# A change to a kernel

A Trainium2 kernel in raw Bass. Each change is traced through the code before it is run; then its result is given, and at the end why.

## The inputs

The reference program's inputs, by name, type and shape:

~~~text
x: float32 [8192, 128]
adj: int32 [8192, 8192]
L0_gnn_W: float32 [128, 128]
L0_gnn_a: float32 [256, 1]
L1_gnn_W: float32 [128, 128]
L1_gnn_a: float32 [64, 1]
L1_gnn_gamma: float32 [128]
L1_gnn_beta: float32 [128]
L2_gnn_W: float32 [128, 128]
L2_gnn_b: float32 [128]
L3_gnn_W_w: float32 [128, 128]
L3_gnn_W_b: float32 [128]
L3_gnn_a: float32 [256, 1]
~~~

## The kernel

This version passes the check below. Parts that the changes do not touch are left out, as marked.

~~~python
# ... lines 1 to 6 stand in the diff
I32 = mybir.dt.int32
U8 = mybir.dt.uint8
U16 = mybir.dt.uint16
ALU = mybir.AluOpType
ACT = mybir.ActivationFunctionType
AX = mybir.AxisListType
RMAX = bass.bass_isa.ReduceOp.max
P = 128
BW = 2048
BANK = 512
SLOTS = 4
QR = 4
CAP = 80.0
EPS = 1e-5
CODE_SCALE = 40.0
CODE_BIAS = 0.4054651 - CODE_SCALE
BIT_GT0 = 5
# ... lines 24 to 41 stand in the diff
    NT = N // P
    NB = N // BW
    BT = BW // P
    NQ = NT // SLOTS
    TURNS = NQ // QR
    BK = BW // BANK
    NG = -(-BT // GT)
    with ExitStack() as ctx:
        def sb(name, shape, dt):
            return ctx.enter_context(nc.sbuf_tensor(name, shape, dt))
        def sem(name):
            return ctx.enter_context(nc.semaphore(name))
        code_dram = nc.dram_tensor("code_dram", [NB * NT, P, BW], U8, kind="Internal").ap()
# ... lines 55 to 63 stand in the diff
        code_f8 = code[:, :, :].bitcast(F8)
        quads = adj_sb[:, :, :].rearrange("p s w -> p (s w)")
        quad_u8 = quads.bitcast(U8).rearrange("p (c s w) -> p c s w", c=QR, s=SLOTS)
        mask_u16 = prob[:, :, :].rearrange("p s w -> p (s w)").bitcast(U16).rearrange(
            "p (m s h w) -> p m s h w", m=MR, s=SLOTS, h=2)
        mask = prob[:, :, :].rearrange("p s w -> p (s w)").bitcast(F16).rearrange(
            "p (m s w) -> p m s w", m=MR, s=SLOTS)
        quad_u16 = quads.bitcast(U16).rearrange("p (c s w) -> p c s w", c=QR, s=SLOTS)
        sums_t = sb("sums_t", [P, BW], F32)
        res = sb("res", [P, BT, D], F32)
# ... lines 74 to 80 stand in the diff
        inv_n = sb("inv_n", [P, P], F32)
# ... lines 82 to 91 left out
        b3_col = sb("b3_col", [P, 1], F32)
# ... lines 93 to 118 stand in the diff
        x_loaded = sem("x_loaded")
        x_t_in = [sem(f"x_t_in{n}") for n in range(4)]
# ... lines 121 to 126 stand in the diff
        s0_ready = sem("s0_ready")
        s0_used = sem("s0_used")
# ... lines 129 to 134 stand in the diff
        def of(layer, name):
            key = f"l{layer}_{name}"
            if key not in named:
                named[key] = sem(key)
            return named[key]
        LAYERS = (0, 1, 2, 3)
# ... lines 141 to 180 stand in the diff
            for dst, src in ((w_raw[:, 0, :], w0), (w_tr[0], w0_t), (w_raw[:, 1, :], w1), (w_raw[:, 2, :], w2_t),
# ... lines 182 to 191 left out
            for k in range(SLOTS):
                sp.dma_start(adj_sb[:, k, :], adj[k]).then_inc(adj_in[k], 16)
            with sp.Fori(1, NB * NQ) as q:
                for k in range(SLOTS):
# ... lines 196 to 209 stand in the diff
                            sp.wait_ge(of(layer, "prob_ready"), (turn - 1) * (QR * SLOTS) + (c + 1) * SLOTS)
                        else:
                            sp.wait_ge(of(layer, "mask_ready"), (turn - 1) * QR + (c + 1))
# ... lines 213 to 229 left out
        def _(act):
            def exps(layer):
                al = ATTENTION[layer]
# ... lines 233 to 253 stand in the diff
                nc.scalar.activation(xs[:, k, 1:D], src[:, j, 1:D], ACT.Identity, scale=v_nat[:, j],
                                     bias=v_mean[:, j]).then_inc(of(layer, "xs_ready"), 1)
                nc.scalar.copy(xs[:, k, 0:1], v_nat[:, j]).then_inc(of(layer, "xs_ready"), 1)
            def take_sums(layer, ib):
# ... lines 258 to 264 stand in the diff
            def pieces(layer, ib):
# ... lines 266 to 286 left out
                def put_result():
# ... lines 288 to 292 left out
                    nc.scalar.copy(x_cur[:, bass.ds(ib * BT, BT), :], res[:, :, :]).then_inc(of(layer, "x_stored"), 1)
                    for g in range(BK):
# ... lines 295 to 300 stand in the diff
                    late[f"deviations_{n}a"] = lambda n=n: deviations(n, upper)
# ... lines 302 to 309 stand in the diff
                for k in range(SLOTS):
                    step = ib * NT + q * SLOTS + k
                    j = bass.ds(q * SLOTS + k, 1)
                    if layer == 0:
                        act.wait_ge(adj_in[k], (ib * NQ + q) * 16 + 16)
                        act.wait_ge(code_stored[k], (ib * NQ + q) * 16 + 16)
                    stationary(layer, j, k, step + 1)
                    if layer == 0:
                        nc.scalar.activation(code_f8[:, k, :].rearrange("p (a h) -> p h a", h=2),
                                             adj_sb[:, k, :].rearrange("p (h a) -> p h a", h=2), ACT.Exp,
                                             scale=CODE_SCALE, bias=code_bias[:, 0:1], saturate=False)\
                            .then_inc(adj_coded, 1)
# ... lines 322 to 327 stand in the diff
                        take_sums(layer, ib - 1)
                    late[k]()
# ... lines 330 to 356 stand in the diff
                        piece()
            act.wait_ge(out_stored, 16 * NB + 16)
        @block.vector
        def _(dve):
            count = [0]
            def link(ins):
                count[0] += 1
                ins.then_inc(dve_chain, 1)
                dve.wait_ge(dve_chain, count[0])
            def prepare_weights():
# ... lines 367 to 380 left out
                link(nc.vector.tensor_scalar(proj[1][:, 0:D], epi[0][:, 0:D], 1.0 / SPLIT, None, ALU.mult))
                link(nc.vector.tensor_scalar(proj[2][:, 0:D], epi[0][:, D:2 * D], 1.0 / SPLIT, None, ALU.mult))
# ... lines 383 to 392 stand in the diff
                    nc.vector.tensor_copy(s_nat[:, ib * BT:(ib + 1) * BT, :], SNAT).then_inc(s0_used, 1)
            def add_h(n):
                if n == 0:
                    dve.wait_ge(x_loaded, 16)
                dve.wait_ge(h_ready, n + 1)
                nc.vector.tensor_tensor(x_cur[:, 4 * n:4 * n + 4, :], epi[n % EB][:, :].rearrange("p (t d) -> p t d", d=D),
                                        x_in[:, 4 * n:4 * n + 4, :], ALU.add).then_inc(h_used, 1)
            def sum_x(ib):
                nc.vector.tensor_reduce(x_part[:, ib, :], x_in[:, ib * BT:(ib + 1) * BT, :].rearrange("p t d -> p d t"),
                                        AX.X, ALU.add).then_inc(of(0, "sum_ready"), 1)
            def mean_copy(layer):
# ... lines 404 to 408 left out
                if layer == 3:
                    ins = nc.vector.tensor_tensor(mean_b[:, :], MEAN, b3_b[:, :], ALU.add)
                else:
# ... lines 412 to 451 stand in the diff
                norms = LAYER_NORMS[layer]
# ... lines 453 to 458 left out
                def residual(groups):
# ... lines 460 to 478 left out
                    for g in groups:
                        for t in range(g * GT, min(g * GT + GT, BT)):
# ... lines 481 to 484 left out
                            else:
                                ins = nc.vector.scalar_tensor_tensor(
# ... lines 487 to 499 stand in the diff
                def scales(n):
                    dve.wait_ge(of(layer, "std_ready"), ib * norms + (n + 1))
                    tie(nc.vector.reciprocal(stat[:, 3, :], stat[:, 2, :]))
                    nc.vector.tensor_tensor(stat[:, 4, :], stat[:, 3, :], stat[:, 0, :], ALU.mult)\
                        .then_inc(of(layer, "scales_ready"), 1)
# ... lines 505 to 511 left out
                def finish():
                    if layer + 1 in MEAN_ROWS:
                        dve.wait_ge(of(layer, "x_stored"), ib + 2)
# ... lines 515 to 533 stand in the diff
                for pair in range(0, SLOTS, 2):
# ... lines 535 to 540 stand in the diff
                    for k in range(pair, pair + 2):
# ... lines 542 to 547 left out
            def codes_in(layer, ib, turn, c):
                dve.wait_ge(of(layer, f"code_in{c}"), (ib * TURNS + turn) * 16 + 16)
# ... lines 550 to 564 stand in the diff
                nc.vector.tensor_scalar(quad_u16[:, c, :, :], quad_u16[:, c, :, :], 0x101 << BIT_GT0, None,
                                        ALU.bitwise_and).then_inc(of(3, "mask_ready"), 1)
                dve.wait_ge(of(3, "mask_ready"), ib * NQ + q + 1)
                for k in range(SLOTS):
                    dve.wait_ge(of(3, "t_ready"), ib * NT + q * SLOTS + (k + 1))
                    halves = prob[:, k, :].rearrange("p (h a) -> p h a", h=2)
                    nc.vector.scalar_tensor_tensor(halves, halves, 1.0,
# ... lines 572 to 582 stand in the diff
                if layer == 3:
                    dve.sem_inc(out_stored, 16)
                else:
                    dve.sem_inc(of(layer, "x_stored"), 1)
# ... lines 587 to 607 stand in the diff
        @block.tensor
        def _(pe):
            def prepare_weights():
# ... lines 611 to 614 left out
                nc.tensor.matmul(epi[1][:, 0:2], w_tr[0], a_cols[:, 0:2], start=True, stop=True)
                nc.tensor.matmul(epi[1][:, 2:4], w_tr[1], a_cols[:, 2:4], start=True, stop=True)
# ... lines 617 to 625 stand in the diff
                        mm = nc.tensor.matmul(SNAT[:, t, :], x_t_sb[ib][:, t * P:(t + 1) * P], sv0[:, :],
                                              start=True, stop=True)
                    mm.then_inc(s0_ready, 1)
# ... lines 629 to 636 stand in the diff
                                          w_raw[:, 0, :], start=True, stop=True)
                mm.then_inc(h_ready, 1)
# ... lines 639 to 650 stand in the diff
                mm.then_inc(of(layer, "col_ready"), 1)
# ... lines 652 to 675 stand in the diff
                            k = t - g * GT
                            mm = nc.tensor.matmul(epi[g % EB][:, k * (D + 1):(k + 1) * (D + 1)],
                                                  sums_t[:, t * P:(t + 1) * P], proj[layer][:, :], start=True, stop=True)
                        mm.then_inc(of(layer, "proj_ready"), 1)
                def next_s():
                    pe.wait_ge(of(layer, "normed"), ib + 1)
                    for g in range(BK):
                        if g >= EB:
                            pe.wait_ge(of(layer, "tr_copied"), ib * BK + (g - EB + 1))
                        for k in range(4):
# ... lines 686 to 696 stand in the diff
                q = turn * QR + c
                first, last = is_at(turn, 0) and c == 0, is_at(turn, TURNS - 1) and c == QR - 1
# ... lines 699 to 702 left out
                for k in range(SLOTS):
# ... lines 704 to 708 left out
                    for h in range(1 if layer in ATTENTION else 2):
                        for b in range(BK):
                            if start and h == 0:
                                pe.wait_ge(of(layer, "sums_ready"), ib * BK + (b + 1))
                            if layer in ATTENTION:
# ... lines 714 to 729 stand in the diff
            for n in range(BK):
# ... lines 731 to 751 stand in the diff
                if layer >= 2:
                    for piece in pieces(layer, NB - 1).values():
# ... lines 754 to 766 left out
def kernel(**inputs):
# ... lines 768 to 774 left out
    for name, lay in _LAYOUT.items():
        a = _np.ascontiguousarray(lay(inputs))
        arrays[f"in_{name}"] = a
        args.append(nc.dram_tensor(f"in_{name}", a.shape, _mybir.dt.from_np(a.dtype), kind="ExternalInput").ap())
# ... lines 779 to 782 left out
~~~

## The check

Each version is built for the chip and then run in the instruction-level simulator with its race detector on. The run must end, and the outputs must be finite and agree with the reference within bounds. A version can fail by a data race, a semaphore race, a deadlock, NaN or inf, wrong values, a read of memory that it has not written, or a refusal by the build. The simulator fills memory that was never written with NaN and refuses most reads of bytes that still belong to an earlier tile.

## Change 1, to the kernel above

~~~diff
--- before.py
+++ after.py
@@ -1,6 +1,7 @@
 import concourse.bass as bass
 from concourse import mybir
 from contextlib import ExitStack
+from math import exp
 F32 = mybir.dt.float32
 F16 = mybir.dt.float16
 F8 = mybir.dt.float8e5
@@ -24,18 +25,20 @@
 BIT_EQ1 = 1
 BIT_2_M7 = 13
 MR = 2
-POS = 16
 PLACES = {
-    "attention": {"project_1": 0, "project_2": 3, "residual_1": 4, "residual_2": 7, "means_0": 8,
-                  "deviations_0a": 9, "deviations_0b": 10, "scales_0": 12, "normalize_0a": 13, "normalize_0b": 14,
-                  "put": 15, "next_s": 15, "finish": 15},
-    "mask": {"project_1": 0, "project_2": 3, "residual_1": 4, "residual_2": 7, "means_0": 7,
-             "deviations_0a": 8, "deviations_0b": 8, "scales_0": 10, "normalize_0a": 11, "normalize_0b": 11,
-             "own_norm": 12, "means_1": 12, "deviations_1a": 13, "deviations_1b": 13, "scales_1": 15,
-             "normalize_1a": 15, "normalize_1b": 15, "put": 12, "next_s": 12, "finish": 15},
+    "attention": {"project_1": 0, "project_2": 3, "project_3": 6, "residual_1": 4, "residual_2": 7,
+                  "residual_3": 10, "mean_rows": 13, "means_0": 16, "deviations_0a": 17, "deviations_0b": 18,
+                  "scales_0": 21, "normalize_0a": 22, "normalize_0b": 23, "put": 27, "finish": 27, "split": 29},
+    "mask": {"project_1": 0, "project_2": 2, "project_3": 4, "residual_1": 4, "residual_2": 6,
+             "residual_3": 8, "mean_rows": 9, "means_0": 10, "deviations_0a": 11, "deviations_0b": 11,
+             "scales_0": 13, "normalize_0a": 14, "normalize_0b": 14, "own_norm": 16, "means_1": 17,
+             "deviations_1a": 17, "deviations_1b": 17, "scales_1": 20, "normalize_1a": 21,
+             "normalize_1b": 21, "put": 15, "next_s": 14, "finish": 23, "split": 23},
 }
+PLACES_OF_TURN = {"attention": QR * SLOTS, "mask": QR * SLOTS // 2}
 GT = 3
 EB = 3
+PROJECTIONS = 3
 SPLIT = 4096.0
 def graph_layers(nc, x, x_t, adj, w0, w0_t, a0, w1, gamma, beta, w2_t, b2, w3, w3_t, a3, b3, out):
     N, D = x.shape
@@ -55,9 +58,9 @@
         code_quads = code_dram.rearrange("(n s) p w -> n p s w", s=SLOTS)
         x_in = sb("x_in", [P, NT, D], F32)
         x_cur = sb("x_cur", [P, NT, D], F32)
-        shared = sb("shared", [P, NT * D], F32)
-        w_row = shared[:, :]
-        parts = shared[:, :].bitcast(F16).rearrange("p (h t d) -> p h t d", h=2, t=NT)
+        w_row = sb("w_row", [P, N], F32)
+        parts = {layer: ap.bitcast(F16).rearrange("p (b h t d) -> p b h t d", b=NB, h=2, t=BT)
+                 for layer, ap in ((1, w_row[:, :]), (2, x_in[:, :, :].rearrange("p t d -> p (t d)")))}
         adj_sb = sb("adj_sb", [P, SLOTS, BW], I32)
         prob = sb("prob", [P, SLOTS, BW], F32)
         code = sb("code", [P, SLOTS, BW], U8)
@@ -74,7 +77,7 @@
         sq = sb("sq", [P, BW], F32)
         sq3 = sq[:, :].rearrange("p (t d) -> p t d", d=D)
         x_t_sb = [prob[:, 3, :], res[:, :, :].rearrange("p t d -> p (t d)"), sq[:, :], sums_t[:, :]]
-        diag = [prob[:, n, 0:BANK] for n in range(2)]
+        s1_wide = {layer: sb(f"s1_wide{layer}", [P, P], F32) for layer in (0, 3)}
         xs = sb("xs", [P, SLOTS, D], F32)
         ident = sb("ident", [P, P], F32)
         ones = sb("ones", [P, P], F32)
@@ -93,26 +96,25 @@
         b2_row = sb("b2_row", [1, D], F32)
         b3_wide = prob[:, 2, 2 * D:3 * D]
         b3_b = sb("b3_b", [P, D], F32)
-        sv0 = sb("sv0", [P, 3], F32)
-        sv3 = sb("sv3", [P, 2], F32)
-        c3 = sb("c3", [P, 2], F32)
-        s_nat = sb("s_nat", [P, NT, 3], F32)
+        sv0 = sb("sv0", [P, 2], F32)
+        sv3 = sb("sv3", [P, 1], F32)
+        c3 = sb("c3", [P, 1], F32)
+        s_nat = sb("s_nat", [P, NT, 2], F32)
         x_part = sb("x_part", [P, NB, D], F32)
         mean_b = sb("mean_b", [P, D], F32)
         t_wide = fold_t[:, :]
         s_max = sb("s_max", [P, 2], F32)
-        w_log = sb("w_log", [P, NT], F32)
-        s2_rel = sb("s2_rel", [P, NT], F32)
-        w_nat = sb("w_nat", [P, NT], F32)
+        w_bias = sb("w_bias", [P, 1], F32)
         r_nat = sb("r_nat", [P, NT], F32)
         v_nat = sb("v_nat", [P, NT], F32)
         v_mean = sb("v_mean", [P, NT], F32)
         den = sb("den", [P, 4, BT], F32)
+        s2_rel = den[:, :, :].rearrange("p a t -> p (a t)")
         stat = sb("stat", [P, 5, BT], F32)
         acc = ctx.enter_context(nc.psum_tensor("acc", [P, BK, BANK], F32))
         epi = [ctx.enter_context(nc.psum_tensor(f"epi{n}", [P, BANK], F32)) for n in range(EB)]
         small = ctx.enter_context(nc.psum_tensor("small", [P, BANK], F32))
-        SNAT = small[:, 16:16 + 3 * BT].rearrange("p (t c) -> p t c", c=3)
+        SNAT = small[:, 16:16 + 2 * BT].rearrange("p (t c) -> p t c", c=2)
         MEAN = small[:, 128:256]
         COL = small[:, 256:257]
         weights_in = sem("weights_in")
@@ -121,6 +123,7 @@
         consts_ready = sem("consts_ready")
         fold_ready = sem("fold_ready")
         fold_products = sem("fold_products")
+        s1_wide_ready = sem("s1_wide_ready")
         weights_ready = sem("weights_ready")
         h_ready = sem("h_ready")
         h_used = sem("h_used")
@@ -129,6 +132,7 @@
         dve_chain = sem("dve_chain")
         adj_in = [sem(f"adj_in{k}") for k in range(SLOTS)]
         adj_coded = sem("adj_coded")
+        quad_used = sem("quad_used")
         code_stored = [sem(f"code_stored{k}") for k in range(SLOTS)]
         out_stored = sem("out_stored")
         named = {}
@@ -141,40 +145,44 @@
         ATTENTION = {0: 0.01, 3: 0.2}
         MEAN_ROWS = (0, 1, 3)
         LAYER_NORMS = {0: 1, 1: 2, 2: 1, 3: 1}
-        S_NEXT = {2: 2}
         def is_at(index, n):
             return isinstance(index, int) and index == n
         def kind(layer):
             return "attention" if layer in ATTENTION else "mask"
+        def nothing():
+            pass
+        NOTHING = [nothing] * (QR * SLOTS)
+        def at_places(layer, items):
+            per_turn = PLACES_OF_TURN[kind(layer)]
+            late = [[] for _ in range(max([place for place, _ in items] + [0]) // per_turn * per_turn + per_turn)]
+            for place, piece in items:
+                late[place].append(piece)
+            return [(lambda those=those: [piece() for piece in those]) for those in late]
+        def placed(layer, pieces):
+            return at_places(layer, [(PLACES[kind(layer)][name], piece) for name, piece in pieces.items()])
         def blocks(eng, layer, quad, first_late, after_first, pieces, peel_last=False):
-            straight = 1 if layer in ATTENTION else 2
-            per_quad = POS // (straight * QR)
+            per_turn = PLACES_OF_TURN[kind(layer)]
+            per_quad = per_turn // QR
+            def turn_of(ib, turn, late):
+                for c in range(QR):
+                    quad(ib, turn, c, late[c * per_quad:(c + 1) * per_quad])
             def one(ib, late):
-                for n in range(straight * QR):
-                    quad(ib, n // QR, n % QR, late[n * per_quad:(n + 1) * per_quad])
-                turn_ends = TURNS - 1 if peel_last else TURNS
+                straight = len(late) // per_turn
+                for turn in range(straight):
+                    turn_of(ib, turn, late[turn * per_turn:(turn + 1) * per_turn])
+                turn_ends = max(TURNS - 1 if peel_last else TURNS, straight)
                 if turn_ends - straight > 1:
                     with eng.Fori(straight, turn_ends) as turn:
-                        for c in range(QR):
-                            quad(ib, turn, c, NOTHING)
-                else:
-                    for c in range(QR):
-                        quad(ib, straight, c, NOTHING)
-                if peel_last:
-                    for c in range(QR):
-                        quad(ib, TURNS - 1, c, NOTHING)
+                        turn_of(ib, turn, NOTHING)
+                else:
+                    for turn in range(straight, turn_ends):
+                        turn_of(ib, turn, NOTHING)
+                for turn in range(turn_ends, TURNS):
+                    turn_of(ib, turn, NOTHING)
             one(0, first_late)
             after_first()
             with eng.Fori(1, NB) as ib:
                 one(ib, placed(layer, pieces(ib - 1)))
-        def nothing():
-            pass
-        NOTHING = [nothing] * POS
-        def placed(layer, pieces):
-            late = [[] for _ in range(POS)]
-            for name, piece in pieces.items():
-                late[PLACES[kind(layer)][name]].append(piece)
-            return [lambda those=those: [piece() for piece in those] for those in late]
         block = ctx.enter_context(nc.Block())
         @block.sync
         def _(sp):
@@ -196,14 +204,20 @@
                     sp.wait_ge(of(0, "prob_ready"), (q - 1) * SLOTS + (k + 1))
                     sp.wait_ge(adj_coded, (q - 1) * SLOTS + (k + 1))
                     sp.dma_start(adj_sb[:, k, :], adj[q * SLOTS + k]).then_inc(adj_in[k], 16)
-            for k in range(SLOTS):
-                sp.wait_ge(code_stored[k], 16 * NB * NQ + 16)
-            sp.wait_ge(of(0, "prob_ready"), NB * NT)
             for layer in (1, 2, 3):
-                if layer > 1:
-                    sp.wait_ge(of(layer - 1, "mask_ready"), NB * NQ)
                 for c in range(QR):
+                    if layer == 1:
+                        sp.wait_ge(of(0, "prob_ready"), NB * NT - SLOTS + (c + 1))
+                        sp.wait_ge(adj_coded, NB * NT - SLOTS + (c + 1))
+                        if c == 0:
+                            for k in range(SLOTS):
+                                sp.wait_ge(code_stored[k], 16 * NB * NQ)
+                    else:
+                        sp.wait_ge(of(layer - 1, "mask_ready"), NB * NQ - QR + (c + 1))
                     sp.dma_start(quad_u8[:, c, :, :], code_quads[c]).then_inc(of(layer, f"code_in{c}"), 16)
+                if layer == 1:
+                    for k in range(SLOTS):
+                        sp.wait_ge(code_stored[k], 16 * NB * NQ + 16)
                 with sp.Fori(1, NB * TURNS) as turn:
                     for c in range(QR):
                         if layer in ATTENTION:
@@ -233,21 +247,20 @@
                 act.wait_ge(of(layer, "logs_ready"), 1)
                 if layer:
                     act.wait_ge(of(layer - 1, "x_stored"), NB + 1)
-                nc.scalar.activation(w_nat[:, :], w_log[:, :], ACT.Exp).then_inc(of(layer, "exps_ready"), 1)
-                nc.scalar.activation(r_nat[:, :], s2_rel[:, :], ACT.Exp, scale=1.0 - al)\
+                nc.scalar.activation(r_nat[:, :], s2_rel, ACT.Exp, scale=1.0 - al)\
                     .then_inc(of(layer, "exps_ready"), 1)
-                nc.scalar.activation(v_nat[:, :], s2_rel[:, :], ACT.Exp, scale=al)\
+                nc.scalar.activation(v_nat[:, :], s2_rel, ACT.Exp, scale=al)\
                     .then_inc(of(layer, "exps_ready"), 1)
-            def row_copies(layer):
-                with act.Fori(0, NT // 8) as g:
-                    for n in range(2):
-                        act.wait_ge(of(layer, "row_ready"), g * 2 + (n + 1))
-                        nc.scalar.copy(w_row[:, bass.ds((g * 2 + n) * BANK, BANK)], epi[n][:, :])\
-                            .then_inc(of(layer, "row_copied"), 1)
-            def split_hi(layer, ib, stored):
-                act.wait_ge(of(layer - 1, "x_stored"), stored)
-                nc.scalar.activation(parts[:, 0, ib * BT:(ib + 1) * BT, 1:D], x_cur[:, ib * BT:(ib + 1) * BT, 1:D],
-                                     ACT.Copy, scale=SPLIT).then_inc(of(layer, "hi_ready"), 1)
+            def first_rows(g):
+                act.wait_ge(of(0, "row_ready"), g + 1)
+                src = acc[:, g, :] if g < BK else small[:, :]
+                nc.scalar.activation(w_row[:, g * BANK:(g + 1) * BANK], src, ACT.Exp, scale=1.0 - ATTENTION[0],
+                                     bias=w_bias[:, 0:1]).then_inc(of(0, "row_exps"), 1)
+            def last_rows(ib):
+                if ib == 0:
+                    act.wait_ge(of(3, "s1_copied"), NB * BK + EB)
+                nc.scalar.activation(w_row[:, ib * BW:(ib + 1) * BW], w_row[:, ib * BW:(ib + 1) * BW], ACT.Exp,
+                                     scale=1.0 - ATTENTION[3], bias=w_bias[:, 0:1]).then_inc(of(3, "row_exps"), BK)
             def stationary(layer, j, k, count):
                 act.wait_ge(of(layer, "prob_used"), count)
                 src = x_in if layer == 0 else x_cur
@@ -258,7 +271,7 @@
                 if layer in ATTENTION:
                     act.wait_ge(of(layer, "prob_used"), ib * NT + (NT + SLOTS))
                 else:
-                    act.wait_ge(of(layer, "quad_used"), ib * NQ + (NQ + MR))
+                    act.wait_ge(quad_used, ((layer - 1) * NB + ib) * NQ + (NQ + MR))
                 for b in range(BK):
                     nc.scalar.copy(sums_t[:, b * BANK:(b + 1) * BANK], acc[:, b, :])\
                         .then_inc(of(layer, "sums_ready"), 1)
@@ -295,6 +308,15 @@
                         act.wait_ge(of(layer, "tr_ready"), ib * BK + (g + 1))
                         nc.scalar.copy(sq[:, g * BANK:(g + 1) * BANK], epi[g % EB][:, :])\
                             .then_inc(of(layer, "tr_copied"), 1)
+                    for g in range(BK):
+                        act.wait_ge(of(3, "s1_ready"), ib * BK + (g + 1))
+                        nc.scalar.copy(w_row[:, bass.ds(ib * BW + g * BANK, BANK)], epi[g % EB][:, :])\
+                            .then_inc(of(3, "s1_copied"), 1)
+                def split():
+                    act.wait_ge(of(layer, "x_stored"), ib + 2)
+                    nc.scalar.activation(parts[layer + 1][:, bass.ds(ib, 1), 0, :, 1:D].rearrange("p b t d -> p (b t) d"),
+                                         x_cur[:, bass.ds(ib * BT, BT), 1:D],
+                                         ACT.Copy, scale=SPLIT).then_inc(of(layer + 1, "hi_ready"), 1)
                 upper, lower = range(BT // 2), range(BT // 2, BT)
                 late = {}
                 for n in range(norms):
@@ -302,8 +324,7 @@
                     late[f"deviations_{n}b"] = lambda n=n: deviations(n, lower)
                     late[f"normalize_{n}a"] = lambda n=n: normalize(n, upper)
                     late[f"normalize_{n}b"] = lambda n=n: normalize(n, lower)
-                if layer > 1:
-                    late["put"] = put_result
+                late.update({"put": put_result} if layer > 1 else {"split": split})
                 return late
             def attention_quad(layer, ib, turn, c, late):
                 q = turn * QR + c
@@ -322,6 +343,10 @@
                         act.wait_ge(adj_coded, step + 1)
                         act.dma_start(code_dram[step], code[:, k, :]).then_inc(code_stored[k], 16)
                     else:
+                        if k == 0 and c == 0 and is_at(turn, 0) and is_at(ib, 0):
+                            act.wait_ge(of(3, "row_capped"), 1)
+                        elif k == 0 and c == 0 and is_at(turn, 0):
+                            act.wait_ge(of(3, "row_capped"), ib + 1)
                         nc.scalar.activation(prob[:, k, :], w_row[:, bass.ds(ib * BW, BW)], ACT.Relu,
                                              scale=r_nat[:, j], bias=minus_1[:, 0:1]).then_inc(of(3, "t_ready"), 1)
                     if k == 1 and c == 0 and is_at(turn, 0) and not is_at(ib, 0):
@@ -330,27 +355,28 @@
             def mask_quad(layer, ib, turn, c, late):
                 if c == 0 and is_at(turn, 0) and not is_at(ib, 0):
                     take_sums(layer, ib - 1)
-                if late is not NOTHING:
-                    late[0]()
-                    late[1]()
+                late[0]()
+                late[1]()
             act.wait_ge(consts_ready, 7)
             for k in range(SLOTS):
                 act.sem_inc(code_stored[k], 16)
             for layer in LAYERS:
                 if layer in ATTENTION:
                     exps(layer)
-                    row_copies(layer)
+                    if layer == 0:
+                        for g in range(BK):
+                            first_rows(g)
+                        late = at_places(0, [(g + 1, lambda g=g: first_rows(g)) for g in range(BK, NB * BK)])
+                    else:
+                        last_rows(0)
+                        late = at_places(3, [(4 * ib - 2, lambda ib=ib: last_rows(ib)) for ib in range(1, NB)])
                     act.wait_ge(of(layer, "bias_ready"), 1)
-                    blocks(act, layer, lambda ib, turn, c, late: attention_quad(layer, ib, turn, c, late), NOTHING, nothing,
+                    blocks(act, layer, lambda ib, turn, c, late: attention_quad(layer, ib, turn, c, late), late, nothing,
                            lambda ib: pieces(layer, ib))
                 else:
                     take_sums(layer - 1, NB - 1)
-                    for ib in range(NB - 1):
-                        split_hi(layer, ib, NB)
-                    late = placed(layer, pieces(layer - 1, NB - 1))
-                    late[POS - 1] = lambda last=late[POS - 1]: (last(), split_hi(layer, NB - 1, NB + 1))
-                    blocks(act, layer, lambda ib, turn, c, late: mask_quad(layer, ib, turn, c, late), late, nothing,
-                           lambda ib: pieces(layer, ib))
+                    blocks(act, layer, lambda ib, turn, c, late: mask_quad(layer, ib, turn, c, late),
+                           placed(layer, pieces(layer - 1, NB - 1)), nothing, lambda ib: pieces(layer, ib))
                 if layer >= 2:
                     take_sums(layer, NB - 1)
                     for piece in pieces(layer, NB - 1).values():
@@ -383,10 +409,14 @@
                 link(nc.vector.tensor_copy(proj[3][:, 0:D], epi[0][:, 2 * D:3 * D]))
                 link(nc.vector.tensor_copy(proj[2][0:1, 0:D], b2_row[:, :]))
                 link(nc.vector.tensor_copy(proj[3][0:1, 0:D], b3_b[0:1, :]))
-                link(nc.vector.memset(sv0[:, 2:3], 1.0 / D))
-                link(nc.vector.tensor_copy(sv0[:, 0:2], epi[1][:, 0:2]))
-                link(nc.vector.tensor_copy(sv3[:, :], epi[1][:, 2:4]))
-                nc.vector.tensor_copy(c3[:, :], epi[1][:, 4:6]).then_inc(weights_ready, 1)
+                nc.vector.tensor_scalar(s1_wide[0][:, :], ones[:, :], epi[1][:, 0:1], None, ALU.mult)\
+                    .then_inc(s1_wide_ready, 1)
+                link(nc.vector.memset(sv0[:, 1:2], 1.0 / D))
+                link(nc.vector.tensor_copy(sv0[:, 0:1], epi[1][:, 1:2]))
+                link(nc.vector.tensor_copy(sv3[:, :], epi[1][:, 3:4]))
+                nc.vector.tensor_scalar(s1_wide[3][:, :], ones[:, :], epi[1][:, 2:3], None, ALU.mult)\
+                    .then_inc(s1_wide_ready, 1)
+                nc.vector.tensor_reduce(c3[:, :], epi[1][:, 4:6], AX.X, ALU.add).then_inc(weights_ready, 1)
             def first_s():
                 for ib in range(NB):
                     dve.wait_ge(s0_ready, ib + 1)
@@ -412,40 +442,36 @@
                     ins = nc.vector.tensor_copy(mean_b[:, :], MEAN)
                 ins.then_inc(of(layer, "mean_ready"), 1)
                 dve.wait_ge(of(layer, "mean_ready"), 1)
+            def cap_row(layer, ib):
+                dve.wait_ge(of(layer, "row_exps"), (ib + 1) * BK)
+                nc.vector.tensor_scalar(w_row[:, ib * BW:(ib + 1) * BW], w_row[:, ib * BW:(ib + 1) * BW], exp(CAP), None,
+                                        ALU.min).then_inc(of(layer, "row_capped"), 1)
             def attention_rows(layer):
                 al = ATTENTION[layer]
                 if layer == 0:
                     dve.wait_ge(s0_used, NB)
                 else:
                     dve.wait_ge(of(2, "s_copied"), NB + 1)
-                    for c in range(2):
-                        link(nc.vector.tensor_scalar(s_nat[:, :, c], s_nat[:, :, c], c3[:, c:c + 1], None, ALU.add))
-                nc.vector.tensor_reduce(s_max[:, 0:1], s_nat[:, :, 1], AX.X, ALU.max)\
+                nc.vector.tensor_reduce(s_max[:, 0:1], s_nat[:, :, 0], AX.X, ALU.max)\
                     .then_inc(of(layer, "smax_ready"), 1)
                 if layer == 0:
                     for n in range(BK):
                         add_h(n)
                 dve.wait_ge(of(layer, "s_all"), 1)
-                link(nc.vector.tensor_scalar(w_log[:, :], s_nat[:, :, 0], s_max[:, 1:2], 1.0 - al, ALU.add, ALU.mult))
-                link(nc.vector.tensor_scalar(w_log[:, :], w_log[:, :], CAP, None, ALU.min))
-                nc.vector.tensor_scalar(s2_rel[:, :], s_nat[:, :, 1], s_max[:, 1:2], None, ALU.subtract)\
+                if layer == 0:
+                    nc.vector.tensor_scalar(w_bias[:, :], s_max[:, 1:2], 1.0 - al, None, ALU.mult)
+                else:
+                    nc.vector.tensor_scalar(w_bias[:, :], s_max[:, 1:2], c3[:, 0:1], 1.0 - al, ALU.add, ALU.mult)
+                nc.vector.tensor_scalar(s2_rel, s_nat[:, :, 0], s_max[:, 1:2], None, ALU.subtract)\
                     .then_inc(of(layer, "logs_ready"), 1)
-                dve.wait_ge(of(layer, "exps_ready"), 3)
-                with dve.Fori(0, NT // 8) as g:
-                    for n in range(2):
-                        dve.wait_ge(of(layer, "row_copied"), g * 2 + (n + 1))
-                        for k in range(4):
-                            t = bass.ds(g * 8 + (n * 4 + k), 1)
-                            nc.vector.tensor_scalar(diag[n][:, k * P:(k + 1) * P], ident[:, :], w_nat[:, t], None,
-                                                    ALU.mult).then_inc(of(layer, "diag_ready"), 1)
+                dve.wait_ge(of(layer, "exps_ready"), 2)
                 if layer == 0:
-                    nc.vector.scalar_tensor_tensor(v_mean[:, :], v_nat[:, :], -1.0, s_nat[:, :, 2], ALU.mult,
+                    nc.vector.scalar_tensor_tensor(v_mean[:, :], v_nat[:, :], -1.0, s_nat[:, :, 1], ALU.mult,
                                                    ALU.mult).then_inc(of(layer, "bias_ready"), 1)
                 else:
                     nc.vector.memset(v_mean[:, :], 0.0).then_inc(of(layer, "bias_ready"), 1)
-                dve.wait_ge(of(layer, "row_copied"), NT // 4 + 2)
-                dve.wait_ge(of(layer, "exps_ready"), 3)
-            CHAIN = {0: 16, 1: 21, 2: 10, 3: 16}
+                cap_row(layer, 0)
+            CHAIN = {0: 19, 1: 24, 2: 11, 3: 19}
             def pieces(layer, ib):
                 done = [0]
                 mean_rows = layer in MEAN_ROWS
@@ -487,13 +513,15 @@
                                     res[:, t, :], src, den[:, 3, t:t + 1],
                                     x_cur[:, bass.ds(ib * BT + t, 1), :].rearrange("p a d -> p (a d)"), ALU.mult, ALU.add)
                         ins.then_inc(of(layer, "proj_read"), 1)
-                def finish_residual():
-                    dve.wait_ge(of(layer, "proj_read"), ib * NG + (NG + EB))
+                def take_mean():
                     if mean_rows:
+                        dve.wait_ge(of(layer, "proj_read"), ib * NG + (NG + EB))
                         tie(nc.vector.tensor_tensor(sq3, den[:, 1, :].unsqueeze(2).to_broadcast([P, BT, D]),
                                                     mean_b[:, :].unsqueeze(1).to_broadcast([P, BT, D]), ALU.mult))
                         tie(nc.vector.tensor_tensor(res[:, :, :], res[:, :, :], sq3, ALU.add))
-                def means():
+                def means(n):
+                    if n == 0:
+                        dve.wait_ge(of(layer, "proj_read"), ib * NG + (NG + EB))
                     tie(nc.vector.tensor_reduce(stat[:, 4, :], res[:, :, :], AX.X, ALU.add))
                     nc.vector.tensor_scalar(stat[:, 0, :], stat[:, 4, :], -1.0 / D, None, ALU.mult)\
                         .then_inc(of(layer, "means_ready"), 1)
@@ -515,19 +543,27 @@
                         nc.vector.tensor_reduce(x_part[:, bass.ds(ib, 1), :].rearrange("p a d -> p (a d)"),
                                                 x_cur[:, bass.ds(ib * BT, BT), :].rearrange("p t d -> p d t"),
                                                 AX.X, ALU.add).then_inc(of(layer + 1, "sum_ready"), 1)
-                    if layer in S_NEXT:
+                    if layer == 2:
                         dve.wait_ge(of(layer, "s_ready"), ib + 1)
-                        nc.vector.tensor_copy(s_nat[:, bass.ds(ib * BT, BT), 0:2], SNAT[:, :, 0:2])\
+                        nc.vector.tensor_copy(s_nat[:, bass.ds(ib * BT, BT), 0:1], SNAT[:, :, 0:1])\
                             .then_inc(of(layer, "s_copied"), 1)
                     assert done[0] == CHAIN[layer], (layer, done[0])
-                def second_residual():
-                    residual(range(EB, NG))
-                    finish_residual()
-                late = {"residual_1": lambda: residual(range(EB)), "residual_2": second_residual, "means_0": means,
-                        "scales_0": lambda: scales(0)}
+                def split():
+                    dve.wait_ge(of(layer + 1, "hi_ready"), ib + 1)
+                    hi_lo = parts[layer + 1][:, bass.ds(ib, 1), :, :, :].rearrange("p b h t d -> p (b h) t d")
+                    nc.vector.memset(hi_lo[:, 0, :, 0:1], 1.0)
+                    nc.vector.memset(hi_lo[:, 1, :, 0:1], 0.0)
+                    nc.vector.scalar_tensor_tensor(hi_lo[:, 1, :, 1:D], x_cur[:, bass.ds(ib * BT, BT), 1:D], SPLIT,
+                                                   hi_lo[:, 0, :, 1:D], ALU.mult, ALU.subtract)\
+                        .then_inc(of(layer + 1, "lo_ready"), 1)
+                late = {f"residual_{n + 1}": lambda n=n: residual(range(n * NG // PROJECTIONS, (n + 1) * NG // PROJECTIONS))
+                        for n in range(PROJECTIONS)}
+                late.update(mean_rows=take_mean, means_0=lambda: means(0), scales_0=lambda: scales(0))
                 if norms == 2:
-                    late.update(own_norm=own_norm, means_1=means, scales_1=lambda: scales(1))
+                    late.update(own_norm=own_norm, means_1=lambda: means(1), scales_1=lambda: scales(1))
                 late["finish"] = finish
+                if layer < 2:
+                    late["split"] = split
                 return late
             def adjacency_quad(ib, turn, c, late):
                 q = turn * QR + c
@@ -535,6 +571,8 @@
                     step = ib * NT + q * SLOTS + pair
                     for k in range(pair, pair + 2):
                         j = bass.ds(q * SLOTS + k, 1)
+                        if k == 0 and c == 0 and is_at(turn, 0):
+                            dve.wait_ge(of(0, "row_capped"), 1 if is_at(ib, 0) else ib + 1)
                         dve.wait_ge(of(0, "prob_used"), step + (k - pair + 1))
                         nc.vector.tensor_scalar(prob[:, k, :], w_row[:, bass.ds(ib * BW, BW)], r_nat[:, j],
                                                 1.0, ALU.mult, ALU.max).then_inc(of(0, "t_ready"), 1)
@@ -550,15 +588,14 @@
             def mask_quad(layer, ib, turn, c, late):
                 bit = BIT_EQ1 if layer == 2 else BIT_GT0
                 codes_in(layer, ib, turn, c)
-                dve.wait_ge(of(layer, "quad_used"), ib * NQ + turn * QR + (c + 1))
+                dve.wait_ge(quad_used, ((layer - 1) * NB + ib) * NQ + turn * QR + (c + 1))
                 nc.vector.tensor_scalar(mask_u16[:, c % MR, :, 0, :], quad_u16[:, c, :, :], 1 << bit, BIT_2_M7 - bit,
                                         ALU.bitwise_and, ALU.logical_shift_left)
                 nc.vector.tensor_scalar(mask_u16[:, c % MR, :, 1, :], quad_u16[:, c, :, :], 1 << (bit + 8),
                                         BIT_2_M7 - bit - 8, ALU.bitwise_and, ALU.logical_shift_left)\
                     .then_inc(of(layer, "mask_ready"), 1)
-                if late is not NOTHING:
-                    late[0]()
-                    late[1]()
+                late[0]()
+                late[1]()
             def attention_quad(ib, turn, c, late):
                 q = turn * QR + c
                 codes_in(3, ib, turn, c)
@@ -572,11 +609,6 @@
                                                    quad_u8[:, c, k, :].rearrange("p (a h) -> p h a", h=2),
                                                    ALU.add, ALU.mult).then_inc(of(3, "prob_ready"), 1)
                     late[k]()
-            def split_lo(layer, ib):
-                bt = slice(ib * BT, (ib + 1) * BT)
-                dve.wait_ge(of(layer, "hi_ready"), ib + 1)
-                nc.vector.scalar_tensor_tensor(parts[:, 1, bt, 1:D], x_cur[:, bt, 1:D], SPLIT, parts[:, 0, bt, 1:D],
-                                               ALU.mult, ALU.subtract).then_inc(of(layer, "lo_ready"), 1)
             prepare_weights()
             first_s()
             for layer in LAYERS:
@@ -587,21 +619,14 @@
                 after_first = (lambda: mean_copy(layer)) if layer in MEAN_ROWS else nothing
                 if layer in ATTENTION:
                     attention_rows(layer)
-                    late = NOTHING
+                    caps = [(8 + 4 * ib if layer == 0 else 4 * ib, lambda ib=ib: cap_row(layer, ib)) for ib in range(1, NB)]
                     if layer == 0:
-                        late = [lambda n=n: sum_x(n) if n < NB else add_h(n) for n in range(POS)]
-                    blocks(dve, layer, adjacency_quad if layer == 0 else attention_quad, late, after_first,
-                           lambda ib: pieces(layer, ib))
-                else:
-                    dve.wait_ge(of(layer, "hi_ready"), 1)
-                    link(nc.vector.memset(parts[:, 0, :, 0:1], 1.0))
-                    link(nc.vector.memset(parts[:, 1, :, 0:1], 0.0))
-                    for ib in range(NB - 1):
-                        split_lo(layer, ib)
-                    late = placed(layer, pieces(layer - 1, NB - 1))
-                    late[POS - 1] = lambda last=late[POS - 1]: (last(), split_lo(layer, NB - 1))
-                    blocks(dve, layer, lambda ib, turn, c, late: mask_quad(layer, ib, turn, c, late), late, after_first,
-                           lambda ib: pieces(layer, ib))
+                        caps += [(n, lambda n=n: sum_x(n) if n < NB else add_h(n)) for n in range(NT // 4)]
+                    blocks(dve, layer, adjacency_quad if layer == 0 else attention_quad, at_places(layer, caps),
+                           after_first, lambda ib: pieces(layer, ib))
+                else:
+                    blocks(dve, layer, lambda ib, turn, c, late: mask_quad(layer, ib, turn, c, late),
+                           placed(layer, pieces(layer - 1, NB - 1)), after_first, lambda ib: pieces(layer, ib))
                 if layer >= 2:
                     for piece in pieces(layer, NB - 1).values():
                         piece()
@@ -617,9 +642,21 @@
                 nc.tensor.matmul(epi[1][:, 4:6], b3_wide, a_cols[:, 2:4], start=True, stop=True)\
                     .then_inc(fold_products, 1)
                 pe.wait_ge(weights_ready, 1)
+            def row_product(g):
+                pe.wait_ge(s1_wide_ready, 1)
+                if g >= BK:
+                    pe.wait_ge(s0_used, NB)
+                    pe.wait_ge(of(0, "row_exps"), g)
+                b = g % BK
+                nc.tensor.matmul(acc[:, b, :] if g < BK else small[:, :], s1_wide[0][:, :],
+                                 x_t_sb[g // BK][:, b * BANK:(b + 1) * BANK], start=True, stop=True)\
+                    .then_inc(of(0, "row_ready"), 1)
             def first_s():
                 for ib in range(NB):
                     pe.wait_ge(x_t_in[ib], 16)
+                    if ib == 0:
+                        for g in range(BK):
+                            row_product(g)
                     if ib:
                         pe.wait_ge(s0_used, ib)
                     for t in range(BT):
@@ -629,8 +666,6 @@
             def h_products(n):
                 if n >= EB:
                     pe.wait_ge(h_used, n - EB + 1)
-                if n == BK:
-                    pe.wait_ge(of(0, "row_copied"), NT // 4 + 2)
                 for k in range(4):
                     t = n % BK * 4 + k
                     mm = nc.tensor.matmul(epi[n % EB][:, k * D:(k + 1) * D], x_t_sb[n // BK][:, t * P:(t + 1) * P],
@@ -639,12 +674,12 @@
             def mean_products(layer):
                 pe.wait_ge(of(layer, "sum_ready"), NB)
                 if layer == 0:
-                    pe.wait_ge(s0_used, NB)
+                    pe.wait_ge(of(0, "row_exps"), NB * BK)
                     for b in range(NB):
                         mm = nc.tensor.matmul(MEAN, inv_n[:, :], x_part[:, b, :], start=(b == 0), stop=(b == NB - 1))
                     mm.then_inc(of(0, "mean_product"), 1)
                     return
-                if layer - 1 in S_NEXT:
+                if layer == 3:
                     pe.wait_ge(of(layer - 1, "s_copied"), NB + 1)
                 for b in range(NB):
                     mm = nc.tensor.matmul(COL, x_part[:, b, :], inv_n[:, 0:1], start=(b == 0), stop=(b == NB - 1))
@@ -652,24 +687,12 @@
                 pe.wait_ge(of(layer, "col_copied"), 1)
                 nc.tensor.matmul(MEAN, t_wide, w_raw[:, layer, :], start=True, stop=True)\
                     .then_inc(of(layer, "mean_product"), 1)
-            def row_products(layer):
-                if layer == 0:
-                    pe.wait_ge(h_used, BK)
-                else:
-                    pe.wait_ge(of(2, "s_copied"), NB + 1)
-                pe.sem_inc(of(layer, "row_copied"), 2)
-                with pe.Fori(0, NT // 8) as g:
-                    for n in range(2):
-                        pe.wait_ge(of(layer, "row_copied"), g * 2 + (n + 1))
-                        pe.wait_ge(of(layer, "diag_ready"), g * 8 + (n * 4 + 4))
-                        nc.tensor.matmul(epi[n][:, :], ones[:, :], diag[n], start=True, stop=True)\
-                            .then_inc(of(layer, "row_ready"), 1)
             def pieces(layer, ib):
                 def project(groups):
                     if groups[0] == 0:
                         pe.wait_ge(of(layer, "sums_ready"), ib * BK + 2 * BK)
-                        if layer in S_NEXT:
-                            pe.wait_ge(of(layer, "s_copied"), ib + 1)
+                        if layer == 2:
+                            pe.wait_ge(of(3, "s1_copied"), ib * BK + EB)
                     for g in groups:
                         pe.wait_ge(of(layer, "proj_read"), ib * NG + (g + 1))
                         for t in range(g * GT, min(g * GT + GT, BT)):
@@ -686,11 +709,18 @@
                             mm = nc.tensor.transpose(epi[g % EB][:, k * P:(k + 1) * P], res[:, g * 4 + k, :], ident[:, :])
                         mm.then_inc(of(layer, "tr_ready"), 1)
                     pe.wait_ge(of(layer, "tr_copied"), ib * BK + BK)
+                    pe.wait_ge(of(2, "s_copied"), ib + 1)
                     for t in range(BT):
-                        mm = nc.tensor.matmul(SNAT[:, t, 0:2], sq[:, t * P:(t + 1) * P], sv3[:, :], start=True, stop=True)
+                        mm = nc.tensor.matmul(SNAT[:, t, 0:1], sq[:, t * P:(t + 1) * P], sv3[:, :], start=True, stop=True)
                     mm.then_inc(of(layer, "s_ready"), 1)
-                late = {"project_1": lambda: project(range(EB)), "project_2": lambda: project(range(EB, NG))}
-                if layer in S_NEXT:
+                    for g in range(BK):
+                        if g >= EB:
+                            pe.wait_ge(of(3, "s1_copied"), ib * BK + (g + 1))
+                        nc.tensor.matmul(epi[g % EB][:, :], s1_wide[3][:, :], sq[:, g * BANK:(g + 1) * BANK],
+                                         start=True, stop=True).then_inc(of(3, "s1_ready"), 1)
+                late = {f"project_{n + 1}": lambda n=n: project(range(n * NG // PROJECTIONS, (n + 1) * NG // PROJECTIONS))
+                        for n in range(PROJECTIONS)}
+                if layer == 2:
                     late["next_s"] = next_s
                 return late
             def quad(layer, ib, turn, c, late):
@@ -714,16 +744,16 @@
                                 mm = nc.tensor.matmul(acc[:, b, :], xs[:, k, :], prob[:, k, b * BANK:(b + 1) * BANK],
                                                       start=start, stop=stop)
                             else:
-                                w = parts[:, h, bass.ds(q * SLOTS + k, 1), :].rearrange("p a d -> p (a d)")
+                                w = parts[layer][:, bass.ds(turn, 1), h, c * SLOTS + k, :].rearrange("p a d -> p (a d)")
                                 mm = nc.tensor.matmul(acc[:, b, :], w, mask[:, c % MR, k, b * BANK:(b + 1) * BANK],
                                                       start=start and h == 0, stop=stop and h == 1)
                     if layer in ATTENTION:
                         mm.then_inc(of(layer, "prob_used"), 1)
                     elif k == SLOTS - 1:
-                        mm.then_inc(of(layer, "quad_used"), 1)
+                        mm.then_inc(quad_used, 1)
                     if layer in ATTENTION:
                         late[k]()
-                    elif k % 2 and late is not NOTHING:
+                    elif k % 2:
                         late[k // 2]()
             prepare_weights()
             first_s()
@@ -731,21 +761,24 @@
                 h_products(n)
             for layer in LAYERS:
                 if layer in ATTENTION:
-                    row_products(layer)
                     pe.sem_inc(of(layer, "prob_used"), SLOTS)
-                else:
-                    pe.sem_inc(of(layer, "quad_used"), MR)
+                elif layer == 1:
+                    pe.sem_inc(quad_used, MR)
                 if layer:
                     pe.wait_ge(of(layer - 1, "sums_ready"), NB * BK + BK)
                 pe.sem_inc(of(layer, "proj_read"), EB)
                 pe.sem_inc(of(layer, "sums_ready"), BK)
-                if layer in S_NEXT:
-                    pe.sem_inc(of(layer, "s_copied"), 1)
-                late = NOTHING
+                if layer == 2:
+                    pe.sem_inc(of(2, "s_copied"), 1)
+                    pe.sem_inc(of(3, "s1_copied"), EB)
                 if layer == 0:
-                    late = [lambda n=n: h_products(n + BK - 1) if 1 <= n <= NT // 4 - BK else None for n in range(POS)]
+                    pe.wait_ge(of(0, "row_exps"), BK)
+                    late = at_places(0, [(g - BK + 1, lambda g=g: (h_products(g), row_product(g)))
+                                         for g in range(BK, NB * BK)])
                 elif layer < 3:
                     late = placed(layer, pieces(layer - 1, NB - 1))
+                else:
+                    late = NOTHING
                 blocks(pe, layer, lambda ib, turn, c, late: quad(layer, ib, turn, c, late), late,
                        (lambda: mean_products(layer)) if layer in MEAN_ROWS else nothing,
                        lambda ib: pieces(layer, ib), peel_last=True)
~~~

### Trace

**Step 1. The diff in order.**
- PLACES, PLACES_OF_TURN: new slots, 16 per attention turn and 8 per mask turn.
- `w_row` stands alone. `parts[1]` aliases `w_row` and `parts[2]` aliases `x_in`. `s1_wide` is new and `diag` goes.
- `sv0`, `sv3`, `c3`, `s_nat` and SNAT shrink. `s2_rel` aliases `den`. `w_bias`, `s1_wide_ready` and one `quad_used` are new.
- `at_places` and `blocks` allow a variable number of straight turns.
- sync: the first code loads of a layer are issued per `c`.
- scalar: `first_rows`, `last_rows`, `split`, `s1_copied`.
- vector: `s1_wide`, `cap_row`, `take_mean`, `split`. The layer-start `hi_ready` wait and memsets go.
- tensor: `row_product`, the `s1_ready` products, `parts[layer]` indexing, and one seed of `quad_used`.

**Step 2. Sizes.** Four `x_t_sb` blocks of 2048 give N=8192, NT=64, NB=4, BT=16, NQ=16, TURNS=4, BK=4, NG=6. `s1_wide` adds 1024 B per partition. Three [P,64] tiles (768 B) and a third of `s_nat` (256 B) go. Space barely moves.

**Step 3. Row algebra.** The old value was exp(min((s1+max)(1-al), 80)). The new one is Exp with scale 1-al and bias max(1-al), then `min` with exp(80), about 5.5e34, which fits fp32. In layer 3 the bias adds `c3`, the sum of the two old shifts, while `s2_rel` is a difference and needs none. Column 0 is now s2 and column 1 the mean, and `v_mean` reads column 1. The values agree.

**Step 4. Can layer 0's late row products deadlock?** PE place p runs `row_product(p+3)`, which waits `row_exps` ≥ p+3. The last needed increment is `first_rows(p+2)` at scalar place p+3. Scalar step p+3 needs `prob_used` ≥ p+4, and after PE step p the count is 4+p+1. Place 2: needs 6, has 7. Place 12: needs 16, has 17. `adj_in` for step p+3 needs `prob_ready` of step p-1, already consumed. `h_products(p+3)` waits `h_used` ≥ p+1, whose last member `add_h(p)` sits at vector place p for p≥4. No cycle forms. `cap_row` at 12, 16, 20 needs scalar places 8, 12, 16.

**Step 5. PSUM reuse.** Products 0..3 use `acc`, and block 0 waits `row_exps` ≥ 4 before overwriting it. Products 4..15 use `small` after `s0_used` ≥ 4 and the previous exp. MEAN waits for 16 exps. In `next_s`, `s1` product 3 reuses epi[0] and waits `s1_copied` ≥ 4ib+4, which is the 3 seeds, 4ib earlier copies and this block's first copy. The next projection waits 4ib+3 in its own ib. Those lines close it.

**Step 6. Alias of parts[1] with w_row.** One block is 2·16·128·2 = 8192 B, exactly 2048 floats of `w_row`. Layer 0's `split(ib)` runs in block ib+1, after `take_sums` waited for every `prob_used` of block ib, so the vector reads of that row block are over. Index `turn`, `c*SLOTS+k` equals tile 16·turn+4c+k. `parts[2]` is first written in layer 1, after the last `x_in` reads.

**Step 7. Last split.** For block 3 it runs at mask place 23, the end of turn 2, and PE needs it in turn 3. The PE wait on `lo_ready` is in lines left out, so it is not judged. `s2_rel` in `den` is read by scalar before `exps_ready` 2, which vector waits for before any new `den` write.

**Step 8. Neighbours of new operands.** `s1_wide` reads `ones` with a [P,1] PSUM scalar. That is one SBUF tensor plus a pointer scalar, and the operand is legal. Whether vector has waited on the constants by then is in omitted lines. `then_inc(..., BK)` adds 4 on a compute instruction; the Trainium skill's overview says compute semaphores increment by 1. Whether 4 is refused does not follow from printed code.

**Step 9. Waits that left with removed blocks.** At layer 1 vector formerly ran `dve.wait_ge(of(layer, "hi_ready"), 1)`. Scalar gave it after `take_sums(0, NB-1)`, which waits `prob_used` ≥ 3·64+68 = 260, so all 256 layer-0 steps had completed. What now orders vector's first mask write, which lands in `prob`?
- `codes_in`: `code_in0` follows `prob_ready` ≥ 253, `adj_coded` and `code_stored`. None comes from PE.
- `dve.wait_ge(quad_used, 1)`: met by `pe.sem_inc(quad_used, MR)`.
- Vector's last layer-0 wait on `prob_used` is at step 255, value 256, which is 4 seeds plus 252 completions. Steps 252..255, covering slots 0..3, remain unproved.
- The layer-0 pieces in this block run only after the first mask writes.

Mask m=0 covers prob slots 0 and 1, and m=1 covers slots 2 and 3. Steps 252 and 253 read exactly the bytes that `c=0` overwrites.

**Step 10. Does the seed prove completion?** It stands after step 255's matmuls in program order, but before `pe.wait_ge(of(layer - 1, "sums_ready"), NB * BK + BK)`, so nothing makes PE wait first. The Trainium skill's PSUM page says a sequencer increment waits only for dispatch of earlier instructions; completion needs the increment on the matmul or on a drain. If `sem_inc` is such an increment, prob reads and mask writes are unordered. The code load usually takes longer than the remaining matmuls, but delay is not an edge.

**Step 11. Layer 2 for contrast.** `quad_used` continues from 64+2, so the first mask of layer 2 waits 65, met by the matmul-attached increment of quad 62. That edge is real. Layer 3's scalar work follows `take_sums(2, NB-1)`. Only the layer 0 to 1 boundary is exposed.

**Step 12. Weighing.** Deadlock, values and space look sound. The strongest fault is the write-after-read race on `prob` entering layer 1. It rests on `sem_inc` being a plain sequencer increment. The `+4` increment and the `ones` read are lesser doubts. The forecast is a data race, with real room for a pass if the seed counts as ordered behind earlier matmuls.

Verdict before the run: it fails with a data race (chance of passing: 48 in 100).

### Result

The version failed with a data race.

~~~text
RaceCondition: Single-core race (core 0)
WRITE(prob) without proper synchronization with prior op READ(prob) which is PE instruction #1211, but this WRITE is only synchronized with PE instructions through #1210.
Prior Instruction I-8309 :  PE Matmult wait:S[l0_xs_ready]>=R[PE_tmp_8306] out=[dt.float32@acc_set:[[2048, 128], [1, 512]]] in=[dt.float32@prob_set:[[8192, 128], [1, 512]], dt.float32@xs_set:[[512, 128], [1, 128]]] start_tensor_calc=False stop_tensor_calc=False tile_size=(128, 128) tile_position=(0, 0) 
Current Instruction I-5235 : DVE TensorScalarPtr wait:S[quad_used]>=1 out=[dt.uint16@prob_set:[[16384, 128], [2048, 4], [1, 1024]]] in=[dt.uint16@adj_sb_set:[[16384, 128], [1, 4096]], 32, 8] op0=AluOpType.bitwise_and reverse0=False op1=AluOpType.logical_shift_left reverse1=False apply_transpose=False is_tensor_scalar_addr=False is_scalar_tensor_tensor=False is_tensor_tensor_scan=False negate_second_output=False 
~~~

## Trying a fix

Step 9 found this. DVE TensorScalarPtr, `wait:S[quad_used]>=1`, writes `prob_set` against PE #1211, an `l0_xs_ready` matmul; #1210 fits the proof ending at step 251. The removed `hi_ready` wait set it off. Vector must wait for all 4 + 256 = 260 `prob_used` counts; other mask boundaries use matmul increments.

~~~diff
--- before.py
+++ after.py
@@ -626,4 +626,6 @@
                            after_first, lambda ib: pieces(layer, ib))
                 else:
+                    if layer == 1:
+                        dve.wait_ge(of(0, "prob_used"), NB * NT + SLOTS)
                     blocks(dve, layer, lambda ib, turn, c, late: mask_quad(layer, ib, turn, c, late),
                            placed(layer, pieces(layer - 1, NB - 1)), after_first, lambda ib: pieces(layer, ib))
~~~

The count 260 is reached only after the increment on step 255's last matmul, so every layer 0 read of `prob` precedes the first mask write. PE's remaining layer 0 steps need only `prob_ready` and scalar work already fed by vector, so no cycle forms. No space or seed changes. The risk is a second fault behind this one, in the `parts` aliases or the `s1_copied` counts of layers 1 to 3. Chance of passing: 80 in 100.

The patched version passed the check.

The run confirms that the wait for 260 closes the reported race and that none of the feared second faults in `parts` or `s1_copied` stops the check; the patched version was not run on a chip. It cures the fault with more order than needed. The mask of `c` 0 overwrites only slots 0 and 1, so 258 is enough before it, and its overlap with steps 254 and 255 is given up. The mask of `c` 1 overwrites slots 2 and 3 and does need 260. The check asks for no other change.

## Why change 1 failed

Before the change, `dve.wait_ge(of(layer, "hi_ready"), 1)` protected the first mask writes of layer 1: scalar gave that increment only after `take_sums` had waited for `prob_used` 3·64+68 = 260.

The deciding rule is in the Trainium skill's PSUM page: a sequencer increment waits for dispatch, not completion. If `sem_inc` is one, as it appears, a chip has the same hole, though the code load's delay may hide it (not run).

The trace in hindsight. The forecast was right. Step 9 decided it, by listing what the removed `hi_ready` wait had carried and counting 256 as 4 seeds plus 252 completions; step 10 added that the seed proves nothing of steps 252..255.

The result settles step 10's "If `sem_inc` is such an increment" for the checker: the seed does not order the matmuls of steps 252..255. The patched version keeps both lesser doubts of step 8, the `then_inc(..., BK)` increment of 4 and the `ones` operand of `s1_wide`, and passed, so the check accepts both. For a chip they were not run. Step 7's `lo_ready` wait rested on left-out lines.

To carry over. When a wait is removed, trace which completions it carried transitively for each buffer whose bytes are reused (here `prob`, which `mask` aliases). Do not count a bare seed increment as proof that earlier matmuls finished.
